# A change to a kernel

A Trainium2 kernel in Tile. Each change is traced through the code before it is run; then its result is given, and at the end why.

## The inputs

From the reference program:

~~~python
kernel_name = 'mk_xattn_ffn_d2_seqx_r4_1a9d7b'
~~~

The reference program's inputs, by name, type and shape:

~~~text
x: float32 [4, 512, 512]
ctx_1024: float32 [4, 512, 256]
L0_xattn_in_proj_w: float32 [512, 256]
L0_xattn_conv_w: float32 [512, 4]
L0_xattn_conv_b: float32 [512]
L0_xattn_x_proj_w: float32 [48, 512]
L0_xattn_dt_proj_w: float32 [512, 16]
L0_xattn_dt_proj_b: float32 [512]
L0_xattn_A_log: float32 [512, 16]
L0_xattn_D: float32 [512]
L0_ffn_gate_weight: float32 [64, 512]
L0_ffn_gate_up_proj: float32 [64, 384, 512]
L0_ffn_down_proj: float32 [64, 512, 192]
L0_ffn_similarity: float32 [64, 64]
L1_xattn_Wq: float32 [512, 2048]
L1_xattn_Wk: float32 [256, 2048]
L1_xattn_Wv: float32 [256, 2048]
L1_xattn_Wo: float32 [2048, 512]
L1_xattn_gq: float32 [128]
L1_xattn_gk: float32 [128]
L1_ffn_w1: float32 [2048, 512]
L1_ffn_w2: float32 [512, 2048]
~~~

## The kernel

This version passes the check below. Parts that the changes do not touch are left out, as marked.

~~~python
from contextlib import ExitStack
import concourse.bass as bass
import concourse.tile as tile
from concourse import mybir
from concourse._compat import with_exitstack
from concourse.masks import make_identity
F32 = mybir.dt.float32
F16 = mybir.dt.float16
BF16 = mybir.dt.bfloat16
I16 = mybir.dt.int16
I32 = mybir.dt.int32
U32 = mybir.dt.uint32
# ... lines 13 to 17 left out
P = 128
B, S, DM = 4, 512, 512
NT = B * S // P
NC = DM // P
CTX = 256
EPS = 1e-5
DS, DC, DR = 16, 4, 16
NG = 4
E, TOPK, SEL, FI = 64, 8, 4, 192
THRESH = 0.5
FL = FI - P
FIRST, THREE = ((96, 4), (64, 16), (32, 42)), 42
ROOM = [2 * P + next((m for m, end in FIRST if i < end), 0) for i in range(E)]
BASE = [2 * i + min(i, THREE) for i in range(E + 1)]
ROWS = [sum(ROOM[:i]) for i in range(E + 1)]
NB = BASE[E]
# ... lines 34 to 39 stand in the diff
class Common:
    def __init__(self, tc, pool):
        nc = tc.nc
        self.tc, self.nc = tc, nc
        self.ident = pool.tile([P, P], F32, name="ident")
        make_identity(nc, self.ident)
        self.ones = pool.tile([P, P], F32, name="ones")
        nc.vector.memset(self.ones, 1.0)
def rsqrt(nc, pool, out, v, tag):
    shape = list(out.shape)
    r = pool.tile(shape, F32, name=f"rs_r_{tag}", tag=f"rs_r_{tag}")
    t = pool.tile(shape, F32, name=f"rs_t_{tag}", tag=f"rs_t_{tag}")
# ... lines 52 to 57 left out
def layernorm_stats(nc, pool, xs, tag):
    n = len(xs)
    mv = pool.tile([P, n, 2], F32, name=f"mv_{tag}", tag=f"mv_{tag}")
    for i, x in enumerate(xs):
        st = pool.tile([P, 6], F32, name=f"st_{tag}", tag=f"st_{tag}")
# ... lines 63 to 65 left out
    nc.vector.tensor_scalar(ve, mv[:, :, 1], EPS, None, ALU.add)
# ... lines 67 to 69 left out
class Plan:
    def __init__(self):
        self.steps = []
    def at(self, time, f, *a):
        self.steps.append((time, len(self.steps), f, a))
    def run(self):
        for *_, f, a in sorted(self.steps, key=lambda x: x[:2]):
            f(*a)
class Gate:
    W = E + SEL
    def __init__(self, cm, x_all, w, dr, const, work, row, psum):
        self.cm, self.x_all, self.dr = cm, x_all, dr
        self.work, self.row, self.psum = work, row, psum
        nc = self.nc = cm.nc
        self.gwT = const.tile([P, NC, E], F32, name="gwT")
        nc.sync.dma_start(self.gwT, w["gate_wT"].rearrange("(c p) e -> p c e", p=P))
        self.four = const.tile([P, TOPK], F32, name="four")
        nc.vector.memset(self.four, 2.0)
        self.half = const.tile([P, 1], F32, name="ghalf")
        nc.vector.memset(self.half, -0.5)
        self.s = {}
    def stats(self, t):
        nc = self.nc
        sts = self.work.tile([P, 6], F32, name="g_st")
        nc.vector.bn_stats(sts, self.x_all[:, t, :])
# ... lines 95 to 97 left out
        nc.gpsimd.tensor_scalar(ve, mv[:, 1:2], EPS, None, ALU.add)
# ... lines 99 to 101 left out
    def norm(self, t):
        nc = self.nc
        mv, rstd = self.s[t]
        xn = self.s[t] = self.row("xn")
        nc.vector.tensor_scalar(xn, self.x_all[:, t, :], mv[:, 0:1], rstd, ALU.subtract, ALU.mult)
        nc.sync.dma_start(self.dr["xn"][t * P:(t + 1) * P, :], xn)
    def turn(self, t):
        xn = self.s[t]
        pt = self.s[t] = self.psum([P, NC, P], "g_pt", t)
        for c in range(NC):
            self.nc.tensor.transpose(pt[:, c, :], xn[:, c * P:(c + 1) * P], self.cm.ident)
    def logits(self, t):
        nc = self.nc
        xT = self.row("xT").rearrange("p (c t) -> p c t", c=NC)
        nc.scalar.copy(xT, self.s[t])
        pl = self.s[t] = self.psum([P, E], "g_pl", t)
        for c in range(NC):
            nc.tensor.matmul(pl, xT[:, c, :], self.gwT[:, c, :], start=c == 0, stop=c == NC - 1)
    def exps(self, t):
# ... lines 121 to 124 left out
        z = self.s[t] = self.work.tile([P, 3, self.W], F32, name="g_z")
        nc.gpsimd.memset(z[:, 0, E:], 2.0)
        nc.scalar.activation(z[:, 0, 0:E], pl, AF.Exp, bias=nmx)
    def top(self, t):
        nc = self.nc
        z = self.s.pop(t)
        top = self.work.tile([P, TOPK], F32, name="g_top")
        nc.vector.max(top, z[:, 0, 0:E])
        nc.vector.match_replace(z[:, 1, 0:E], top, z[:, 0, 0:E], -1.0)
        nc.vector.tensor_copy(self.four[:, 0:SEL], top[:, 0:SEL])
        nc.vector.match_replace(z[:, 2, :], self.four, z[:, 0, :], -1.0)
        nc.gpsimd.memset(z[:, 1, E:], 0.0)
        nc.sync.dma_start(self.dr["z"][t], z)
        return z
    STEPS = "stats", "norm", "turn", "logits", "exps", "top"
@with_exitstack
def ssm_phase(ctx, cm, x_all, w, kv, dr):
    tc, nc = cm.tc, cm.nc
    pool = {n: ctx.enter_context(tc.tile_pool(name=f"a_p{n}", bufs=n)) for n in (1, 2, 3, 4, 5, 6)}
    cp = ctx.enter_context(tc.tile_pool(name="a_const", bufs=1))
    small = ctx.enter_context(tc.tile_pool(name="a_small", bufs=2))
    dp = ctx.enter_context(tc.tile_pool(name="a_dram", bufs=1, space=DRAM))
    ps = ctx.enter_context(tc.tile_pool(name="a_ps", bufs=1, space=PSUM))
    py = ctx.enter_context(tc.tile_pool(name="a_py", bufs=1, space=PSUM))
    pda = ctx.enter_context(tc.tile_pool(name="a_pda", bufs=2, space=PSUM))
    KC = CTX // P
    NP = DS // 2
    R = 64
    def load_x(b):
        nc.sync.dma_start(x_all[:, b * NC:(b + 1) * NC, :],
                          w["x"][b * S:(b + 1) * S, :].rearrange("(c p) d -> p c d", p=P))
    winT = pool[4].tile([P, KC, DM], F32, name="winT", tag="bb")
    nc.sync.dma_start(winT, w["in_proj_wT"].rearrange("(k p) e -> p k e", p=P))
    vecs = {}
    for n, shape in (("conv_w", [P, NC, DC]), ("conv_b", [P, NC]), ("D", [P, NC])):
        t = vecs[n] = cp.tile(shape, F32, name=f"v_{n}")
# ... lines 161 to 165 left out
    for at, rows_ in ((slice(0, DR), slice(0, DR)), (slice(R // 2, R), slice(DR, DR + 2 * DS))):
        nc.scalar.dma_start(xpT[:, :, at],
                            w["x_proj_wT"][:, rows_].rearrange("(c p) k -> p c k", p=P))
    dtT = cp.tile([DR + 1, DM], F32, name="dtT")
# ... lines 170 to 175 left out
    bc_dram = dp.tile([B, R // 2, S], F32, name="bc_dram")
    wcv_dram = dp.tile([P, KC, DC, DM], F32, name="wcv_dram")
    st = {}
    def load_ctx(b, again=False):
        t = pool[2].tile([P, KC, S + DC - 1], F32, name="ctxb")
        nc.vector.memset(t[:, :, 0:DC - 1], 0.0)
        nc.sync.dma_start(t[:, :, DC - 1:],
                          w["ctxT"][:, b * S:(b + 1) * S].rearrange("(k p) s -> p k s", p=P))
# ... lines 184 to 186 left out
        st[b] = dict(ctx=t, w=[], u=[], gz=[], delta=[], du=[], bb=[], cb=[],
                     mv=small.tile([P, NC, 2], F32, name="mv"))
    def load_wcv(b, c):
        t = pool[2].tile([P, KC, DC, P], F32, name="wcvc")
        nc.sync.dma_start(t, wcv_dram[:, :, :, c * P:(c + 1) * P])
        st[b]["w"].append(t)
    def conv(b, c, parts):
        s = st[b]
        if 0 in parts:
            s["pin"] = ps.tile([P, S], F32, name="pin")
        for i in parts:
            k, j = divmod(i, DC)
            nc.tensor.matmul(s["pin"], s["w"][c][:, k, j, :], s["ctx"][:, k, j:j + S], start=i == 0,
                             stop=i == KC * DC - 1)
    def take_conv(b, c):
        u = pool[6].tile([P, S], F32, name="u")
        nc.scalar.activation(u, st[b]["pin"], AF.Identity, bias=vecs["conv_b"][:, c:c + 1])
        st[b]["u"].append(u)
    def conv_0(c):
        s = st[0]
        pin = (ps if c % 2 else py).tile([P, S], F32, name="pin0", tag="pa" if c % 2 else "yT")
        for k in range(KC):
            nc.tensor.matmul(pin, winT[:, k, c * P:(c + 1) * P], s["ctx"][:, k, DC - 1:],
                             start=k == 0, stop=k == KC - 1)
        xin = pool[2].tile([P, S + DC - 1], F32, name="xin", tag="wcvc")
        nc.gpsimd.memset(xin[:, 0:DC - 1], 0.0)
        nc.scalar.copy(xin[:, DC - 1:], pin)
        u = pool[6].tile([P, S], F32, name="u")
        nc.vector.tensor_scalar(u, xin[:, DC - 1:], vecs["conv_w"][:, c, DC - 1:],
                                vecs["conv_b"][:, c:c + 1], ALU.mult, ALU.add)
        for j in range(DC - 1):
# ... lines 218 to 221 left out
    def fold():
        cw = pool[4].tile([P, DC, DM], F32, name="cw", tag="cb")
        nc.sync.dma_start(cw, w["conv_wT"].unsqueeze(0).to_broadcast([P, DC, DM]))
        for k, tag in enumerate(("bb", "cb")):
            t = pool[4].tile([P, DC, DM], F32, name=f"wcv{k}", tag=tag)
            nc.gpsimd.tensor_tensor(t, winT[:, k:k + 1, :].to_broadcast([P, DC, DM]), cw,
# ... lines 228 to 232 left out
    def stats(b, c):
        sts = small.tile([P, 6], F32, name="st_a")
        nc.vector.bn_stats(sts, x_all[:, b * NC + c, :])
        nc.vector.bn_aggr(st[b]["mv"][:, c, :], sts)
    def norm(b):
        s = st[b]
        ve = small.tile([P, NC], F32, name="ve_a")
        nc.gpsimd.tensor_scalar(ve, s["mv"][:, :, 1], EPS, None, ALU.add)
        s["rstd"] = small.tile([P, NC], F32, name="rstd_a")
        nc.gpsimd.tensor_tensor(s["rstd"], ve, half, ALU.pow)
        s["nmr"] = small.tile([P, NC], F32, name="nmr")
        nc.gpsimd.tensor_tensor(s["nmr"], s["mv"][:, :, 0], s["rstd"], ALU.mult)
        nc.gpsimd.tensor_scalar(s["nmr"], s["nmr"], -1.0, None, ALU.mult)
    def silu_gz(b):
        s = st[b]
        for c in range(NC):
            gz = pool[5].tile([P, S], F32, name="gz")
            nc.scalar.activation(gz, x_all[:, b * NC + c, :], AF.Silu, bias=s["nmr"][:, c:c + 1],
                                 scale=s["rstd"][:, c:c + 1])
            s["gz"].append(gz)
    def project(b):
        pd = st[b]["pd"] = ps.tile([R, S], F32, name="pd", tag="pa")
        for c in range(NC):
            nc.tensor.matmul(pd, xpT[:, c, :], st[b]["u"][c], start=c == 0, stop=c == NC - 1)
    def take_project(b):
        xd = st[b]["xd"] = pool[1].tile([R, S], F32, name="xd")
        nc.scalar.activation(xd, st[b]["pd"], AF.Identity, bias=cm.ident[0:R, DR:DR + 1])
        nc.sync.dma_start(bc_dram[b], xd[R // 2:, :])
    def rows(b, g):
        for name, row in (("bb", g * NG), ("cb", DS + g * NG)):
            t = pool[4].tile([P, NG, S], F32, name=name, tag=name)
            nc.sync.dma_start(
                t, bc_dram[b, row:row + NG, :].unsqueeze(0).to_broadcast([P, NG, S]))
            st[b][name].append(t)
    def steps_a(b, c):
        s = st[b]
        pdt = s["pdt"] = ps.tile([P, S], F32, name="pdt", tag="pa")
        nc.tensor.matmul(pdt, dtT[:, c * P:(c + 1) * P], s["xd"][0:DR + 1, :], start=True,
                         stop=True)
        e, wt = (pool[1].tile([P, S], F32, name=n) for n in ("e", "wt"))
        s["e"], s["wt"] = e, wt
        nc.scalar.activation(e, pdt, AF.Abs)
        nc.scalar.activation(e, e, AF.Exp, scale=-1.0)
        nc.scalar.activation(wt, e, AF.Identity, bias=cm.ones[:, 0:1])
    def steps_ln(b):
        s = st[b]
        s["ln"] = (pool[5].tile([P, S], F32, name="ln", tag="gz") if b == 0 else
                   ps.tile([P, S], F32, name="ln", tag="pin"))
        nc.scalar.activation(s["ln"], s["wt"], AF.Ln)
    def steps_b(b, c):
        s = st[b]
        e, wt, ln = s["e"], s["wt"], s["ln"]
        nc.vector.scalar_tensor_tensor(e, wt, 1.0, e, ALU.subtract, ALU.subtract)
# ... lines 286 to 293 left out
    VT = H // HG * (S // P)
    pvs, wvs = {}, {}
    def load_wv(n):
        g = n // (S // P) % (H // HG)
        cols = slice(g * HG * HD, (g + 1) * HG * HD)
        wvs[n // (S // P)] = t = pool[2].tile([P, KC, HG * HD], F32, name="Wv")
        nc.sync.dma_start(t, w["Wv"][:, cols].rearrange("(k p) e -> p k e", p=P))
    def values(b, n, Wv):
        g, kc = divmod(n, S // P)
        pv = pvs[b, n] = ps.tile([P, HG * HD], F32, name="pv")
        at = slice(DC - 1 + kc * P, DC - 1 + (kc + 1) * P)
        for k in range(KC):
            nc.tensor.matmul(pv, st[b]["ctx"][:, k, at], Wv[:, k, :], start=k == 0,
# ... lines 307 to 313 stand in the diff
    dBus, dAs, hcs, yTs = {}, {}, {}, {}
    def inputs(q):
        if q < len(seq):
            b, c, i = seq[q]
            j = i % 2 * 2
            dBus[q] = pool[3].tile([P, 2, S], F32, name="dBu")
            nc.gpsimd.tensor_tensor(dBus[q], st[b]["bb"][i // 2][:, j:j + 2, :],
                                    st[b]["du"][c].unsqueeze(1).to_broadcast([P, 2, S]), ALU.mult)
    def decays(q):
        if q < len(seq):
            b, c, i = seq[q]
            dAs[q] = pda.tile([P, 2, S], F32, name="dA")
            for j in range(2):
                n = 2 * i + j
                nc.scalar.activation(dAs[q][:, j, :], st[b]["delta"][c], AF.Exp,
                                     scale=negA[:, c, n:n + 1])
    def scan(q):
# ... lines 331 to 334 left out
        dA, dBu = dAs.pop(q), dBus.pop(q)
# ... lines 336 to 340 left out
    def turn_onto(yT, t, first, last):
        for lc in range(NC):
            nc.tensor.matmul(yT[:, lc, :], t[:, lc * P:(lc + 1) * P], cm.ident,
                             is_transpose=True, start=first and lc == 0, stop=last,
                             skip_group_check=True)
    def sums(q):
# ... lines 347 to 351 left out
        hc = hcs.pop(q)
# ... lines 353 to 356 left out
    def direct(b, c):
        st[b]["Du"] = pool[1].tile([P, S], F32, name="Du")
        nc.scalar.activation(st[b]["Du"], st[b]["u"][c], AF.Copy, scale=vecs["D"][:, c:c + 1])
    def gate(b, c):
        s = st[b]
        pg = ps.tile([P, NC, P], F32, name="pgz", tag="pa")
        for lc in range(NC):
            nc.tensor.transpose(pg[:, lc, :], s["gz"][c][:, lc * P:(lc + 1) * P], cm.ident)
        s["pgz"] = pg
    def take_gate(b, c):
        s = st[b]
        s["gzT"] = pool[1].tile([P, NC, P], F32, name="gzT")
        nc.scalar.copy(s["gzT"], s["pgz"])
    def result(b, c):
        t = pool[1].tile([P, NC, P], F32, name="yg")
        nc.vector.tensor_tensor(t, yTs.pop((b, c)), st[b]["gzT"], ALU.mult)
        xv = x_all[:, b * NC:(b + 1) * NC, c * P:(c + 1) * P]
        nc.gpsimd.tensor_tensor(xv, xv, t, ALU.add)
    def ahead(b, s):
# ... lines 376 to 390 left out
        if s in (22, 24, 26, 28):
            steps_b(b, (s - 22) // 2)
        if s in (20, 22, 24, 26):
            steps_a(b, (s - 20) // 2)
        if s in (21, 23, 25, 27):
            steps_ln(b)
        if s == 28:
            silu_gz(b)
        if s == 20 and b + 1 < B:
            start(b + 1)
        if s == 20 and b + 1 == B:
# ... lines 402 to 416 stand in the diff
        load_wcv(b, 1)
    load_ctx(0)
    load_x(0)
    for c in range(NC):
        conv_0(c)
    fold()
    project(0)
    take_project(0)
    for g in range(DS // NG):
        rows(0, g)
    for b in range(1, B):
        load_x(b)
    for c in range(NC):
        stats(0, c)
    norm(0)
    steps_a(0, 0)
    steps_ln(0)
    steps_b(0, 0)
    decays(0)
    inputs(0)
    inputs(1)
    start(1)
    load_wv(0)
# ... lines 440 to 445 stand in the diff
        scan(q)
        if i == 3:
            direct(b, c)
        if q == 0:
            silu_gz(0)
        if q in (4, 6, 13):
            steps_b(0, len(st[0]["du"]))
        if q in (2, 4, 11):
            steps_a(0, len(st[0]["du"]))
        if q in (3, 5, 12):
            steps_ln(0)
        late = 6 if c == NC - 1 or q < NP else 1
        if i == late + 1:
            take_gate(b, c)
        if b + 1 < B:
# ... lines 461 to 468 stand in the diff
            values((b + 1) % B, q % SL // 2, wvs[q // 8])
# ... lines 470 to 476 stand in the diff
@with_exitstack
def moe_phase(ctx, cm, x_all, w, kv, dr, out):
    tc, nc = cm.tc, cm.nc
    keep = ctx.enter_context(tc.tile_pool(name="b_keep", bufs=1))
    dp = ctx.enter_context(tc.tile_pool(name="b_dram", bufs=1, space=DRAM))
    y_dram = dp.tile([ROWS[E], DM], F32, name="y_dram")
    z_dram = dp.tile([NOV * P, DM], F32, name="z_dram")
    r = dict(wk=keep.tile([P, NT, TOPK], F32, name="wk"),
             pos=keep.tile([P, NT, TOPK], I32, name="pos"),
             tok=keep.tile([P, 3, E], I32, name="tok"),
             widx=keep.tile([P, E], I32, name="widx"),
# ... lines 488 to 491 left out
    with ExitStack() as es:
        more = es.enter_context(tc.tile_pool(name="b_more", bufs=1))
        with tc.manual_schedule():
            route(cm, x_all, w, kv, dr, r, more)
        experts(cm, w, kv, dr, y_dram, r, tern, more)
        many = nc.values_load(r["many"][0:1, 0:1], min_val=0, max_val=NOV)
        with tc.If(many > 0):
            rest(cm, x_all, w, dr["xn"], z_dram, r, many)
    with tc.manual_schedule():
        attend(cm, x_all, w, kv, y_dram, r["wk"], r["pos"], tern, out)
@with_exitstack
def combine(ctx, cm, x_all, y_dram, wk, pos):
    gp = ctx.enter_context(cm.tc.tile_pool(name="b_comb", bufs=8))
    for t in range(NT):
        for k in range(TOPK):
            combine_slot(cm, gp, x_all, y_dram, wk, pos, t, k)
def combine_slot(cm, pool, x_all, y_dram, wk, pos, t, k):
    nc = cm.nc
    yg = gather(nc, pool, "yg", DM, y_dram[:, :], pos[:, t, k:k + 1])
    nc.vector.scalar_tensor_tensor(x_all[:, t, :], yg, wk[:, t, k:k + 1], x_all[:, t, :],
                                   ALU.mult, ALU.add)
@with_exitstack
def route(ctx, cm, x_all, w, kv, dr, r, more):
    tc, nc = cm.tc, cm.nc
    cp = ctx.enter_context(tc.tile_pool(name="r_const", bufs=1))
    p2 = ctx.enter_context(tc.tile_pool(name="r_p2", bufs=2))
    ps = ctx.enter_context(tc.tile_pool(name="r_ps", bufs=1, space=PSUM))
    pt2 = ctx.enter_context(tc.tile_pool(name="r_pt", bufs=2, space=PSUM))
    vec, gp, act, pe = nc.vector, nc.gpsimd, nc.scalar, nc.tensor
    plan = Plan()
    LOW, SL = 11, TOPK
    HALF = NT // 2
    c = {}
    def small_psum(shape, dtype=F32):
        return ps.tile(shape, dtype, name="psmall")
    def consts():
        def iota(shape, name, pattern, base=0, mult=0, dtype=I32, pool=cp):
            t = pool.tile(shape, dtype, name=name)
            gp.iota(t, pattern=pattern, base=base, channel_multiplier=mult)
            return t
        def cast(t, name, dtype=F32):
            f = cp.tile(list(t.shape), dtype, name=name)
            act.copy(f, t)
# ... lines 535 to 538 left out
        c["col"] = iota([P, 3, E, SL], "col", [[1, 3], [16, E], [0, SL]], dtype=I16)
        c["lin"] = iota([P, P, SL], "lin", [[1, P], [0, SL]], dtype=I16)
        c["bias"] = cast(iota([1, HALF, E], "bias_i", [[0, HALF], [1 << LOW, E]]), "bias", BF16)
        c["ones"] = cp.tile([P, P], F16, name="ones16")
        vec.memset(c["ones"], 1.0)
        c["onesb"] = cp.tile([1, P], BF16, name="onesb")
        vec.memset(c["onesb"], 1.0)
        c["ident"] = cast(cm.ident, "ident16", F16)
        before = cp.tile([P, P], F32, name="before")
        gp.affine_select(out=before, in_=cm.ones, pattern=[[1, P]], compare_op=ALU.is_gt, fill=0.0,
                         base=0, channel_multiplier=-1)
        c["before"] = cast(before, "before16", F16)
        gp.affine_select(out=sim, in_=sim, pattern=[[1, E]], compare_op=ALU.not_equal, fill=1.0,
# ... lines 552 to 583 stand in the diff
            vec.tensor_tensor(d, c["prow"][:, a * E:(a + 1) * E], cm.ident[0:E, 0:E], ALU.mult)
            s = cp.tile([E, 1], F32, name=name)
            vec.tensor_reduce(s, d, AX.X, ALU.add)
            return s
        all_c, prim_c = col(0, "all_c"), col(1, "prim_c")
        pm = cp.tile([E, E], F32, name="pm")
        vec.tensor_scalar(pm, c["prow"][:, E:], 0.5, None, ALU.is_ge)
        cand = cp.tile([E, E], F32, name="cand")
        vec.tensor_tensor(cand, sim, pm, ALU.mult)
        vec.tensor_scalar(pm, pm, 1.0, 3e38, ALU.subtract, ALU.mult)
        vec.tensor_tensor(cand, cand, pm, ALU.add)
        best = cp.tile([E, 8], F32, name="best")
# ... lines 596 to 605 left out
        vec.tensor_scalar(mapc, prim_c, 0.5, None, ALU.is_lt)
# ... lines 607 to 616 left out
    def remap(h):
        pm = ps.tile([P, HALF, E], F32, name=f"pc{h}", tag=f"big{h}")
        for t in range(h * HALF, (h + 1) * HALF):
            pe.matmul(pm[:, t % HALF, :], mT[:, t, :], c["map"], start=True, stop=True)
        vec.tensor_scalar(chosen[:, h * HALF:(h + 1) * HALF, :], pm, 1.0, None, ALU.min)
    def ranks(h):
        pr = c["rank", h] = ps.tile([P, HALF, E], F32, name=f"pr{h}", tag=f"big{h}")
        f = "p t e -> p (t e)"
        ch = chosen[:, h * HALF:(h + 1) * HALF, :]
        pe.matmul(pr.rearrange(f), c["onesb"], c["bias"].rearrange(f), start=True, stop=False,
# ... lines 627 to 629 left out
        for t in range((h + 1) * HALF - 1):
            n = min(HALF, (h + 1) * HALF - 1 - t)
            pe.matmul(pr[:, HALF - n:, :], c["ones"], bmid(chosen[:, t, :], n), start=False,
                      stop=t == (h + 1) * HALF - 2, skip_group_check=True)
    codes = r["codes"] = more.tile([P, NT, E], F32, name="codes")
    top = r["top"] = more.tile([P, NT, TOPK], F32, name="slot_codes")
    def code(h):
        at = slice(h * HALF, (h + 1) * HALF)
        vec.scalar_tensor_tensor(codes[:, at, :], c["rank", h], 1.0, chosen[:, at, :], ALU.add,
                                 ALU.mult)
        for t in range(h * HALF, (h + 1) * HALF):
            vec.max(top[:, t, :], codes[:, t, :])
    col = cp.tile([P, NT, TOPK], I16, name="slot_col")
    lin = cp.tile([P, NT, TOPK], I16, name="slot_lin")
    def decode(h):
        at = slice(h * HALF, (h + 1) * HALF)
        v = p2.tile([P, HALF, TOPK], I32, name="v")
        vec.tensor_scalar(v, top[:, at, :], -1.0, None, ALU.add)
        for out, op, by in ((col, ALU.arith_shift_right, 7), (lin, ALU.bitwise_and, P - 1)):
            t = p2.tile([P, HALF, TOPK], I32, name="v2")
            vec.tensor_scalar(t, v, by, None, op)
            vec.tensor_copy(out[:, at, :], t)
    def onehots(t):
        ol = p2.tile([P, P, SL], F16, name="ol")
        vec.tensor_tensor(ol, bmid(lin[:, t, :], P), c["lin"], ALU.is_equal)
        ob = p2.tile([P, 3 * E, SL], F16, name="ob")
        vec.tensor_tensor(ob, bmid(col[:, t, :], 3 * E), c["col"].rearrange("p a e k -> p (a e) k"),
                          ALU.is_equal)
        ot = p2.tile([P, P, SL], F16, name="ot")
        act.activation(ot, ol, AF.Copy, scale=c["tok"][:, t:t + 1])
        c["ot", t], c["ob", t] = ot, ob
    def tokens(t):
        if t == 0:
            c["list"] = pt2.tile([P, 3 * E], F32, name="plist", tag="pt")
        ot, ob = c.pop(("ot", t)), c.pop(("ob", t))
        for k in range(SL):
            pe.matmul(c["list"], ot[:, :, k], ob[:, :, k], start=t == 0 and k == 0,
                      stop=t == NT - 1 and k == SL - 1)
    def totals():
        c["tot"] = small_psum([E, E])
        for t in range(NT):
            pe.matmul(c["tot"], c["ones"][:, 0:E], chosen[:, t, :], start=t == 0, stop=t == NT - 1)
    def places():
        d = p2.tile([E, E], F32, name="diag")
        vec.tensor_tensor(d, c["tot"], cm.ident[0:E, 0:E], ALU.mult)
        cnt = r["count"] = more.tile([E, 1], F32, name="count")
# ... lines 676 to 678 left out
        ks = cp.tile([E, E], F32, name="keys")
# ... lines 680 to 683 left out
        c["at"] = cp.tile([E, E], F16, name="at")
        vec.tensor_scalar(c["at"], c["e"][0:E, :], place, None, ALU.is_equal)
# ... lines 686 to 688 left out
        rows = cp.tile([P, E], F32, name="rows")
        vec.tensor_scalar(rows, pp, float(P), c["lane"], ALU.mult, ALU.add)
        vec.tensor_copy(r["widx"], rows)
    def to_places():
        ls = cp.tile([P, 3, E], F16, name="ls")
        act.copy(ls, c["list"].rearrange("p (a e) -> p a e", a=3))
        pl = ps.tile([E, 3, P], F16, name="plT", tag="big0")
        for a in range(3):
            pe.transpose(pl[:, a, :], ls[:, a, :], c["ident"])
        lT = cp.tile([E, 3, P], F16, name="lT")
        act.copy(lT, pl)
        pk = ps.tile([P, 3, E], F32, name="ptok", tag="big1")
# ... lines 701 to 724 stand in the diff
        plan.at(T + 6 + h * 1.5, ranks, h)
        plan.at(T + 7.5 + h * 4, code, h)
        plan.at(T + 11 + h * 4, decode, h)
    plan.at(T + 8, totals)
    plan.at(T + 10.5, places)
    plan.at(T + 12, weight_rows)
    U = T + 17
    for t in range(NT):
        plan.at(U + 1.7 * t, onehots, t)
# ... lines 734 to 792 stand in the diff
    nc.gpsimd.indirect_dma_start(out=t[0:n, :], out_offset=None, in_=table,
                                 in_offset=bass.IndirectOffsetOnAxis(ap=index, axis=0))
    return t
class Expert:
    def __init__(self, cm, wp, sp, ps, pg, po, w, xn_dram):
        self.cm, self.nc = cm, cm.nc
        self.wp, self.sp, self.ps, self.pg, self.po = wp, sp, ps, pg, po
        self.w, self.xn_dram = w, xn_dram
    def load(self, widx, toks):
        nc, s = self.nc, {}
        s["n"] = [t.shape[0] for t in toks]
        s["xg"] = [gather(nc, self.wp, f"xg{min(j, 1)}", DM, self.xn_dram[:, :], t)
                   for j, t in enumerate(toks)]
        s["wg"] = gather(nc, self.wp, "wg", NC * 2 * FI, self.w["gate_up"], widx).rearrange(
            "p (c f) -> p c f", c=NC)
        s["wd"] = gather(nc, self.wp, "wd", 2 * DM, self.w["down"], widx).rearrange(
            "p (j h) -> p j h", j=2)
        return s
    def turn_x(self, s):
        nc = self.nc
        s["xT"] = self.sp.tile([P, NC, 3 * P], F32, name="xT")
        for j, n in enumerate(s["n"]):
            pt = self.ps.tile([P, NC, P], F32, name="pt")
            for c in range(NC):
                nc.tensor.transpose(pt[:, c, 0:n], s["xg"][j][0:n, c * P:(c + 1) * P],
                                    self.cm.ident[0:n, 0:n])
            out = s["xT"][:, :, j * P:j * P + n]
            (nc.vector.tensor_copy if j == 1 else nc.scalar.copy)(out, pt[:, :, 0:n])
    def gate_up(self, s):
        nc, n = self.nc, sum(s["n"])
        pgs = []
        for m in range(3):
            pg = self.pg.tile([P, 3 * P], F32, name="pg")
            for c in range(NC):
                nc.tensor.matmul(pg[:, 0:n], s["wg"][:, c, m * P:(m + 1) * P], s["xT"][:, c, 0:n],
# ... lines 828 to 836 left out
        nc.scalar.copy(h[0:FL, 1, 0:n], h[FL:, 1, 0:n])
    def down(self, s, outs):
        nc = self.nc
        pos = []
        for j, n in enumerate(s["n"]):
            po = self.po.tile([P, DM], F32, name="po")
# ... lines 843 to 845 left out
        for j, n in enumerate(s["n"]):
            half = slice(0, FL) if j == 0 else slice(FL, P)
            nc.tensor.matmul(pos[j][0:n, :], s["h"][half, 1, j * P:j * P + n],
                             s["wd"][half, 1, :], start=False, stop=True)
        for j, (n, po, out) in enumerate(zip(s["n"], pos, outs)):
            yo = self.sp.tile([P, DM], F32, name="yo")
            (nc.scalar.copy if j == 1 else nc.vector.tensor_copy)(yo[0:n, :], po[0:n, :])
            nc.sync.dma_start(out, yo[0:n, :])
@with_exitstack
def experts(ctx, cm, w, kv, dr, y_dram, r, tern, more):
    tc, nc = cm.tc, cm.nc
    wp = ctx.enter_context(tc.tile_pool(name="e_w", bufs=4))
    sp = ctx.enter_context(tc.tile_pool(name="e_s", bufs=2))
    ps = ctx.enter_context(tc.tile_pool(name="e_ps", bufs=2, space=PSUM))
    pg = ctx.enter_context(tc.tile_pool(name="e_pg", bufs=3, space=PSUM))
    po = ctx.enter_context(tc.tile_pool(name="e_po", bufs=3, space=PSUM))
    ex = Expert(cm, wp, sp, ps, pg, po, w, dr["xn"])
    tp = ctx.enter_context(tc.tile_pool(name="e_t", bufs=2))
    tasks = slot_tasks(cm, dr, kv, r, more, ps) + tern.tasks(tp, ps)
    st = {}
# ... lines 866 to 869 left out
    def rows(i):
        ends = list(range(ROWS[i], ROWS[i + 1], P)) + [ROWS[i + 1]]
        return zip(ends, ends[1:])
    for i in range(E + 2):
        if i < E:
            st[i] = ex.load(r["widx"][:, i:i + 1],
# ... lines 876 to 879 left out
        if i >= 2:
            ex.down(st.pop(i - 2), [y_dram[r0:r1, :] for r0, r1 in rows(i - 2)])
        while tasks and i >= 2 and done <= (i - 2) / every:
            tasks.pop(0)()
            done += 1
    assert not tasks
def slot_tasks(cm, dr, kv, r, pool, ps):
    nc = cm.nc
    vec, gp, act, pe = nc.vector, nc.gpsimd, nc.scalar, nc.tensor
    c = {}
    codes, chosen = r["codes"], r["chosen"]
    wt = r["weights"] = pool.tile([P, NT, E], F32, name="wt")
    tmp = pool.tile([P, NT, E], F32, name="slot_tmp")
    LOW = 11
    top = pool.tile([P, NT, TOPK], F32, name="slot_top")
    def room_of(out, places, t):
        vec.tensor_scalar(out, places, float(FIRST[0][1]), None, ALU.is_lt)
        vec.tensor_scalar(out, out, float(FIRST[0][0] - FIRST[1][0]), float(2 * P), ALU.mult,
                          ALU.add)
        for (m, end), less in zip(FIRST[1:], [m for m, _ in FIRST[2:]] + [0]):
            vec.tensor_scalar(t, places, float(end), float(m - less), ALU.is_lt, ALU.mult)
            vec.tensor_tensor(out, out, t, ALU.add)
    def rooms():
# ... lines 903 to 905 left out
        vec.tensor_tensor(nov, r["count"], room, ALU.subtract)
# ... lines 907 to 909 left out
        first = c["first"] = pool.tile([E, 1], F32, name="s_first")
        vec.tensor_scalar(first, place, float(2 * P), None, ALU.mult)
        for (m, end), less in zip(FIRST, [m for m, _ in FIRST[1:]] + [0]):
            vec.tensor_scalar(t, place, float(end), float(m - less), ALU.min, ALU.mult)
            vec.tensor_tensor(first, first, t, ALU.add)
# ... lines 915 to 920 left out
        vec.tensor_tensor(first, first, e, ALU.subtract)
    def many():
        pp = ps.tile([1, 1], F32, name="pmany", tag="pt")
        pe.matmul(pp, r["nov"], cm.ones[0:E, 0:1], start=True, stop=True)
        vec.tensor_copy(r["many"], pp)
    def row(name):
        d = pool.tile([E, E], F32, name="s_diag")
        vec.tensor_scalar(d, cm.ident[0:E, 0:E], c[name], None, ALU.mult)
        pp = ps.tile([P, E], F32, name="prow", tag="pt")
        pe.matmul(pp, cm.ones[0:E, :], d, start=True, stop=True)
        c[name] = pool.tile([P, E], F32, name=f"s_{name}_row")
        vec.tensor_copy(c[name], pp)
    def load():
        nc.sync.dma_start(wt, dr["z"][:, :, 0, 0:E].rearrange("t p e -> p t e"))
    def weigh(n):
        if n == 0:
            vec.tensor_tensor(wt, wt, r["m48"][:, :, 0, :], ALU.mult)
        elif n == 1:
            s = pool.tile([P, NT], F32, name="s_sum")
            vec.tensor_reduce(s, wt, AX.X, ALU.add)
            vec.tensor_scalar(s, s, 1e-12, None, ALU.max)
            vec.reciprocal(s, s)
            vec.tensor_tensor(wt, wt, s.unsqueeze(2).to_broadcast([P, NT, E]), ALU.mult)
    def remap(q):
        at = slice(q * NC, (q + 1) * NC)
        pt = ps.tile([E, NC, P], F32, name="pwT", tag="pt")
        for j in range(NC):
            pe.transpose(pt[:, j, :], wt[:, q * NC + j, :], cm.ident)
        wT = pool.tile([E, NC, P], F32, name="s_wT")
        act.copy(wT, pt)
# ... lines 951 to 953 left out
        act.copy(wt[:, at, :], pw)
    def inside(n):
# ... lines 956 to 959 left out
        elif n == 2:
            vec.tensor_tensor(codes, codes, bmid(c["first"], NT), ALU.add)
        elif n == 3:
            vec.tensor_tensor(codes, codes, tmp, ALU.mult)
    def tops(q):
        for t in range(q * NC, (q + 1) * NC):
            vec.max(top[:, t, :], codes[:, t, :])
    def weight(k):
        vec.tensor_tensor(tmp, codes, top[:, :, k:k + 1].to_broadcast([P, NT, E]), ALU.is_equal)
        vec.tensor_tensor(tmp, tmp, wt, ALU.mult)
        vec.tensor_reduce(r["wk"][:, :, k:k + 1], tmp, AX.X, ALU.add)
    def finish():
        f = pool.tile([P, NT, TOPK], F32, name="s_f")
        vec.tensor_scalar(f, top, 0.5, None, ALU.is_ge)
        vec.tensor_tensor(r["wk"], r["wk"], f, ALU.mult)
        vec.tensor_scalar(f, top, -1.0, 0.0, ALU.add, ALU.max)
        vec.tensor_copy(r["pos"], f)
    def key_norms(n):
        cols = B * H * (S // P)
        if n == 0:
            c["rk"] = pool.tile([P, cols], F32, name="krk")
            nc.sync.dma_start(c["rk"], kv["ms"][:, :])
            h = pool.tile([P, 1], F32, name="khalf")
            gp.memset(h, -0.5)
            gp.tensor_tensor(c["rk"], c["rk"], h.to_broadcast([P, cols]), ALU.pow)
            return
        pt = ps.tile([P, P], F32, name="kpt", tag="pt")
        pe.transpose(pt, c["rk"][:, (n - 1) * P:n * P], cm.ident)
        rows = pool.tile([P, P], F32, name="krows")
        act.copy(rows, pt)
        nc.sync.dma_start(kv["r"][(n - 1) * P:n * P, :], rows)
    calls = [(load,), (rooms,), (many,), (row, "limit"), (row, "first"), (weigh, 0), (weigh, 1)]
# ... lines 992 to 997 left out
def rest(ctx, cm, x_all, w, xn_dram, z_dram, r, many):
    tc, nc = cm.tc, cm.nc
    vec, gp = nc.vector, nc.gpsimd
    cp = ctx.enter_context(tc.tile_pool(name="o_const", bufs=1))
    p2 = ctx.enter_context(tc.tile_pool(name="o_p2", bufs=2))
    shape = [P, NT, TOPK]
    def iota(shape, name, pattern, mult=0, dtype=F32):
# ... lines 1005 to 1017 left out
    with tc.tile_pool(name="o_ps", bufs=1, space=PSUM) as ps:
# ... lines 1019 to 1042 left out
        vec.tensor_scalar(v, r["top"], -1.0, None, ALU.add)
# ... lines 1044 to 1046 left out
        ef, inner, over, wo, row = (cp.tile(shape, F32, name=f"o_{n}")
# ... lines 1048 to 1061 left out
        vec.tensor_scalar(inner, r["top"], 0.5, None, ALU.is_ge)
# ... lines 1063 to 1103 left out
    wp = ctx.enter_context(tc.tile_pool(name="o_w", bufs=1))
    ps = ctx.enter_context(tc.tile_pool(name="o_eps", bufs=1, space=PSUM))
    pg = ctx.enter_context(tc.tile_pool(name="o_pg", bufs=3, space=PSUM))
    ex = Expert(cm, wp, wp, ps, pg, ps, w, xn_dram)
    with tc.For_i(0, many, 1) as i:
        at = wp.tile([P, 2], I32, name="o_at")
# ... lines 1110 to 1116 left out
class Ternary:
    def __init__(self, cm, keep, w):
        self.cm, self.w = cm, w
        self.out = [keep.tile([P, NC * DH], BF16, name=f"w{n}") for n in (1, 2)]
        self.mean = [keep.tile([P, 1], F32, name=f"wmean{n}") for n in (1, 2)]
        self.identb = keep.tile([P, P], BF16, name="identb")
        self.part = [keep.tile([P, NC], F32, name=f"part{n}") for n in (1, 2)]
        self.ws = [keep.tile([P, 1], F32, name=f"ws{n}") for n in (1, 2)]
    def tasks(self, pool, ps):
        cm, nc = self.cm, self.cm.nc
        def load(n, c):
            t = pool.tile([P, DH], F32, name="wf")
            src = self.w[f"w{n + 1}T"].rearrange("(c p) o -> c p o", p=P)
            if n == 0:
                nc.sync.dma_start(t, src[c])
            else:
                nc.sync.dma_start(t.rearrange("p (k o) -> p k o", k=NC),
                                  src[c * NC:(c + 1) * NC].rearrange("k p o -> p k o"))
            return t
# ... lines 1136 to 1160 left out
def attend(ctx, cm, x_all, w, kv, y_dram, wk, pos, tern, out):
    tc, nc = cm.tc, cm.nc
    pool = {n: ctx.enter_context(tc.tile_pool(name=f"c_p{n}", bufs=n)) for n in (1, 2, 3, 4, 7)}
    small = ctx.enter_context(tc.tile_pool(name="c_small", bufs=3))
# ... lines 1165 to 1169 left out
    KB = S // P
# ... lines 1171 to 1175 left out
    xnTs, st = {}, {}
# ... lines 1177 to 1180 left out
        for _ in range(n):
# ... lines 1182 to 1184 left out
        for _ in range(n):
# ... lines 1186 to 1197 left out
        st[name, t] = mv, rstd
    def normed(t, name):
        mv, rstd = st.pop((name, t))
        xn = st[name, t] = pool[1].tile([P, DM], F32, name=f"xn_{name}")
        nc.vector.tensor_scalar(xn, x_all[:, t, :], mv[:, 0:1], rstd, ALU.subtract, ALU.mult)
        return xn
    def turn_x(t):
        xn = st.pop(("c", t))
# ... lines 1206 to 1222 left out
    def load_kv(n):
        if n < len(heads):
            b, g, h = heads[n]
            kT = pool[3].tile([HD, S], F32, name="kT")
            nc.sync.dma_start(kT, kv["k"][b, g * HG + h])
            rk = pool[2].tile([HD, S], F32, name="rk")
            first = (b * H + g * HG + h) * KB
# ... lines 1230 to 1234 left out
    def norm_k(n):
        if n < len(heads):
            kT, rk = ks[n]
            nc.gpsimd.tensor_tensor(kT, kT, rk, ALU.mult)
            ks[n] = kT
    def queries(b, g, i):
# ... lines 1241 to 1245 left out
        sq = pool[1].tile([P, HG, HD], F32, name="sq")
        nc.scalar.activation(sq, pq, AF.Square)
        s["q"] = pq, sq
    def norm_q(b, g):
        pq, sq = st[b, g]["q"]
        ms = small.tile([P, HG], F32, name="qms")
# ... lines 1252 to 1269 left out
    def scores(n, i):
        b, g, h = heads[n]
        pscore = psc.tile([P, S], F32, name="psc")
        nc.tensor.matmul(pscore, st[b, g]["qT"][:, h, i * P:(i + 1) * P], ks[n],
                         start=True, stop=True)
        mx = small.tile([P, 1], F32, name="mx")
        nc.vector.tensor_reduce(mx, pscore, AX.X, ALU.max, negate=True)
        e = pool[3].tile([P, S], F32, name="e")
        tot = small.tile([P, 1], F32, name="tot")
        nc.scalar.activation(e, pscore, AF.Exp, bias=mx, accum_out=tot)
        es[n, i] = e, tot
    def weights(n, i):
        e, tot = es[n, i]
        nc.vector.reciprocal(tot, tot)
        nc.vector.tensor_scalar(e, e, tot, None, ALU.mult)
    def turn(n, i):
        if i == 0:
            eTs[n] = pool[1].tile([P, KB, S], F32, name="eT")
        e, _ = es.pop((n, i))
# ... lines 1289 to 1327 left out
    def ffn_x(t):
        xn = normed(t, "d")
        mx = small.tile([P, 1], F32, name="mxa")
        nc.vector.tensor_reduce(mx, xn, AX.X, ALU.max, apply_absolute_value=True)
# ... lines 1332 to 1337 left out
    def ffn_xT(t):
        de, xq = ff.pop(t)
        xT = pool[1].tile([P, NC, P], BF16, name="Tx")
        turn_b(xT, xq, NC, "x")
        ff[t] = de, xT
    def ffn_up(t):
        de, xT = ff.pop(t)
# ... lines 1345 to 1366 left out
        at = slice(n * CH, (n + 1) * CH)
# ... lines 1368 to 1384 left out
    def store(t):
        nc.sync.dma_start(out[t * P:(t + 1) * P, :], ff.pop(t))
# ... lines 1387 to 1389 left out
    last = len(groups) - 1
# ... lines 1391 to 1407 left out
        at = n % H
# ... lines 1409 to 1490 left out
    def first(i):
# ... lines 1492 to 1527 left out
def whole(ctx, tc, io):
    nc = tc.nc
    keep = ctx.enter_context(tc.tile_pool(name="keep", bufs=1))
    x_all = keep.tile([P, NT, DM], F32, name="x_all")
    cm = Common(tc, keep)
    dp = ctx.enter_context(tc.tile_pool(name="kv", bufs=1, space=DRAM))
    kv = dict(v=dp.tile([B, H // HG, P, S // P, HG * HD], F32, name="v_dram"),
              k=dp.tile([B, H, HD, S], F32, name="k_dram"),
              ms=dp.tile([P, B * H * (S // P)], F32, name="ms_dram"),
              r=dp.tile([B * H * (S // P), P], F32, name="r_dram"))
    dr = dict(xn=dp.tile([B * S, DM], F32, name="xn_dram"),
# ... lines 1539 to 1542 left out
def kernel(**inputs):
# ... lines 1544 to 1551 left out
    cols = np.r_[0:FI, FI + P:2 * FI, FI:FI + P]
# ... lines 1553 to 1589 left out
~~~

## The check

Each version is built for the chip and then run in the instruction-level simulator with its race detector on. The run must end, and the outputs must be finite and agree with the reference within bounds. A version can fail by a data race, a semaphore race, a deadlock, NaN or inf, wrong values, a read of memory that it has not written, or a refusal by the build. The simulator fills memory that was never written with NaN and refuses most reads of bytes that still belong to an earlier tile. Tile gives a tile its slot at its first write; tiles of one tag take their slots in the order in which the code first writes them, while other ready work may be reordered; a deadlock over slots is found when the kernel is built.

## Change 1, to the kernel above

~~~diff
--- before.py
+++ after.py
@@ -34,6 +34,8 @@
 NOV = (B * S * TOPK - (P + 1)) // P
 H, HD = 16, 128
 HG = 4
+KEYS_EARLY = [(b, h) for g in range(H // HG) for b in (B - 1, 0)
+              for h in range(g * HG, (g + 1) * HG) if b or h < 8]
 DH = 2048
 RESET = 1e30
 MAGIC = 12582912.0
@@ -307,7 +309,7 @@
                              stop=k == KC - 1)
     def take_values(b, n):
         g, kc = divmod(n, S // P)
-        v = pool[1].tile([P, HG * HD], F32, name="v")
+        v = pool[2].tile([P, HG * HD], F32, name="v")
         nc.scalar.copy(v, pvs.pop((b, n)))
         nc.sync.dma_start(kv["v"][b, g, :, kc, :], v)
     seq = [(b, c, i) for b in range(B) for c in range(NC) for i in range(NP)]
@@ -402,15 +404,20 @@
             load_ctx(0, again=True)
         if s in (26, 28, 30, 31):
             rows(b, (26, 28, 30, 31).index(s))
-    router = Gate(cm, x_all, w, dr, cp, cp,
-                  lambda n: pool[1].tile([P, DM], F32, name=f"g_{n}",
-                                         tag={"xn": "e", "xT": "wt"}[n]),
-                  lambda shape, name, t: ps.tile(shape, F32, name=name,
-                                                 tag="pin" if t % NC == NC - 1 else "pa"))
-    def scores(b, s):
-        for j, first in enumerate((3, 9, 12, 15)):
-            if 0 <= s - first < len(Gate.STEPS):
-                getattr(router, Gate.STEPS[s - first])(b * NC + j)
+    keys = Keys(cm, w, kv, cp, small, lambda n: pool[1].tile([P, S], F32, name=f"k_{n}",
+                                                             tag={"sq": "e", "kT": "wt"}[n]),
+                lambda shape, name: ps.tile(shape, F32, name=name,
+                                            tag={"pk": "pin", "kpss": "pa"}[name]),
+                lambda b: (st[b]["ctx"], DC - 1), lambda: pool[2].tile([P, KC, HG * HD], F32,
+                                                                       name="k_w", tag="wcvc"))
+    jobs = list(KEYS_EARLY)
+    chunks = list(dict.fromkeys(h // HG for _, h in jobs))
+    def some_keys(s):
+        if s not in (1, 5, 9, 13, 17, 21, 24, 30):
+            b, h = jobs.pop(0)
+            keys.task(b, h)
+            if jobs and jobs[0][1] // HG != h // HG and chunks:
+                keys.load(chunks.pop(0))
     def start(b):
         load_ctx(b)
         load_wcv(b, 0)
@@ -440,6 +447,7 @@
     SL = NC * NP
     for q, (b, c, i) in enumerate(seq):
         inputs(q + 2)
+        keys.evict()
         decays(q + 1)
         if i == 2 and q > 2:
             result(*seq[q - 3][:2])
@@ -461,8 +469,8 @@
             ahead(b + 1, q % SL)
         if i == late:
             gate(b, c)
-        if b > 0:
-            scores(b - 1, q % SL)
+        if b == B - 2 and q % SL in (18, 22):
+            keys.load(chunks.pop(0))
         if q % 8 == 2 and q + 8 < len(seq):
             load_wv(q // 2 + 4)
         if q % SL % 2 == 0:
@@ -470,7 +478,12 @@
         else:
             take_values((b + 1) % B, q % SL // 2)
         sums(q - 1)
+        if b == B - 1:
+            some_keys(q % SL)
     sums(len(seq) - 1)
+    assert not jobs
+    keys.squares()
+    keys.take()
     result(B - 1, NC - 1)
 def bmid(ap, n):
     return ap.unsqueeze(1).to_broadcast([ap.shape[0], n, ap.shape[1]])
@@ -552,32 +565,35 @@
                          base=0, channel_multiplier=-1)
         c["lanes"] = cp.tile([E, P], F16, name="lanes")
         act.copy(c["lanes"], c["lane"][0:E, :].to_broadcast([E, P]))
-    zs = cp.tile([P, NT - NC, 3, Gate.W], F32, name="zs")
-    nc.sync.dma_start(zs, dr["z"][0:NT - NC].rearrange("t p a e -> p t a e"))
     sim = cp.tile([E, E], F32, name="sim")
     nc.sync.dma_start(sim, w["similarity"])
     router = Gate(cm, x_all, w, dr, cp, p2, lambda n: p2.tile([P, DM], F32, name=f"g_{n}"),
                   lambda shape, name, t: pt2.tile(shape, F32, name=name, tag="pt"))
-    keys = Keys(cm, w, kv, cp, p2, ps)
+    ctxT = cp.tile([P, CTX // P, B * S], F32, name="k_ctx")
+    nc.sync.dma_start(ctxT, w["ctxT"].rearrange("(k p) s -> p k s", p=P))
+    turns = [0]
+    def key_psum(shape, name):
+        turns[0] += name == "pk"
+        return ps.tile(shape, F32, name=name, tag=f"pk{turns[0] % 2}" if name == "pk" else name)
+    keys = Keys(cm, w, kv, cp, p2, lambda n: p2.tile([P, S], F32, name=f"k_{n}"), key_psum,
+                lambda b: (ctxT, b * S),
+                lambda: p2.tile([P, CTX // P, HG * HD], F32, name="k_w"))
     m48 = r["m48"] = more.tile([P, NT, 2, E], F16, name="m48")
     mT = cp.tile([E, NT, P], F16, name="mT")
-    def mask(t, n, z):
-        for a in range(2):
-            vec.tensor_scalar(m48[:, t:t + n, a, :], z[:, :, 1 + a, 0:E], 0.0, None, ALU.is_lt)
-    def count(ts):
-        if "prow" not in c:
+    def mask(t):
+        z = router.top(t)
+        vec.tensor_scalar(m48[:, t], z[:, 1:, 0:E], 0.0, None, ALU.is_lt)
+    def count(t):
+        if t == 0:
             c["prow"] = small_psum([E, 2 * E])
-        for t in ts:
-            pe.matmul(c["prow"], c["ones"][:, 0:E], m48[:, t].rearrange("p a e -> p (a e)"),
-                      start=t == 0, stop=t == NT - 1)
-    def turn_mask(h, ts):
-        if ("mT", h) not in c:
+        pe.matmul(c["prow"], c["ones"][:, 0:E], m48[:, t].rearrange("p a e -> p (a e)"),
+                  start=t == 0, stop=t == NT - 1)
+        h, i = divmod(t, HALF)
+        if i == 0:
             c["mT", h] = ps.tile([E, HALF, P], F16, name=f"pm{h}", tag=f"big{h}")
-        for t in ts:
-            pe.transpose(c["mT", h][:, t % HALF, :], m48[:, t, 0, :], c["ident"])
-    def take_mask(h, ts):
-        at = slice(ts[0] % HALF, ts[-1] % HALF + 1)
-        act.copy(mT[:, ts[0]:ts[-1] + 1, :], c["mT", h][:, at, :])
+        pe.transpose(c["mT", h][:, i, :], m48[:, t, 0, :], c["ident"])
+    def take_mask(h):
+        act.copy(mT[:, h * HALF:(h + 1) * HALF, :], c["mT", h])
     def mapping():
         def col(a, name):
             d = p2.tile([E, E], F32, name="diag")
@@ -701,24 +717,31 @@
         for a in range(3):
             pe.matmul(pk[:, a, :], lT[:, a, :], c["at"], start=True, stop=True)
         vec.tensor_copy(r["tok"], pk)
-    early = list(range(NT - NC))
-    late = list(range(NT - NC, NT))
+    PACE = 3
+    jobs = [(b, h) for g in range(H // HG) for b in range(B) for h in range(g * HG, (g + 1) * HG)
+            if (b, h) not in KEYS_EARLY]
+    left = [sum(h // HG == g for _, h in jobs) for g in range(H // HG)]
+    keys.load(0)
+    keys.load(1)
+    def some_keys():
+        b, h = jobs.pop(0)
+        keys.evict()
+        keys.task(b, h)
+        g = h // HG
+        left[g] -= 1
+        if left[g] == 0 and g + 2 < H // HG:
+            keys.load(g + 2)
     plan.at(0.1, consts)
-    for j, t in enumerate(late):
+    for t in range(NT):
         for name, d in zip(Gate.STEPS, (0, 2, 2.7, 3.8, 5.5, 7.2)):
             if name == "top":
-                plan.at(3 * j + d, lambda t=t: mask(t, 1, router.top(t).unsqueeze(1)))
+                plan.at(PACE * t + d, mask, t)
             else:
-                plan.at(3 * j + d, getattr(router, name), t)
-    plan.at(1, mask, 0, NT - NC, zs)
-    plan.at(6, count, early)
-    plan.at(6, turn_mask, 0, early[:HALF])
-    plan.at(7, turn_mask, 1, early[HALF:])
-    plan.at(8.6, take_mask, 0, early[:HALF])
-    T = 17.5
-    plan.at(T, count, late)
-    plan.at(T, turn_mask, 1, late)
-    plan.at(T + 0.6, take_mask, 1, early[HALF:] + late)
+                plan.at(PACE * t + d, getattr(router, name), t)
+        plan.at(PACE * t + 8.4, count, t)
+        if t % HALF == HALF - 1:
+            plan.at(PACE * t + 8.6, take_mask, t // HALF)
+    T = PACE * (NT - 1) + 8.4
     plan.at(T + 0.7, mapping)
     for h in range(2):
         plan.at(T + 4 + h * 0.7, remap, h)
@@ -734,59 +757,70 @@
         plan.at(U + 1.7 * t + 3, tokens, t)
     V = U + 1.7 * NT + 4
     plan.at(V, to_places)
-    n = B * H
-    for i in range(n):
-        plan.at(0.5 + (V - 1) * i / n if i < n // 2 else V + 1 + i, keys.task, i)
-    plan.at(V + 2 * n, keys.store)
+    times = [PACE * t + 3.3 for t in range(1, NT, 2)]
+    times += [T + 0.8 + 3.5 * i for i in range(int((V - T) / 3.5))]
+    times += [V + 1 + i for i in range(len(jobs) - len(times))]
+    for time in times:
+        plan.at(time, some_keys)
     plan.run()
+    keys.evict()
+    keys.squares()
+    keys.take()
 class Keys:
     KC = CTX // P
     KB = S // P
-    def __init__(self, cm, w, kv, const, p2, ps):
+    def __init__(self, cm, w, kv, const, small, row, psum, ctx, weights):
         nc = cm.nc
-        self.cm, self.nc, self.w, self.kv, self.p2, self.ps = cm, nc, w, kv, p2, ps
+        self.cm, self.nc, self.w, self.kv = cm, nc, w, kv
+        self.small, self.row, self.psum, self.ctx, self.weights = small, row, psum, ctx, weights
         gains = const.tile([HD, 2], F32, name="gains")
         nc.sync.dma_start(gains[:, 0:1], w["gq"])
         nc.sync.dma_start(gains[:, 1:2], w["gk"])
         self.gkq = const.tile([HD, 1], F32, name="gkq")
         nc.gpsimd.tensor_tensor(self.gkq, gains[:, 0:1], gains[:, 1:2], ALU.mult)
         nc.gpsimd.tensor_scalar(self.gkq, self.gkq, HD ** -0.5, None, ALU.mult)
-        self.ms = const.tile([P, B * H * self.KB], F32, name="kms")
-        self.ctx, self.last = {}, None
-    def task(self, i):
-        nc, w = self.nc, self.w
-        b, h = divmod(i, H)
-        if h == 0:
-            t = self.ctx[b] = self.p2.tile([P, self.KC, S], F32, name="k_ctx")
-            nc.sync.dma_start(t, w["ctxT"][:, b * S:(b + 1) * S].rearrange("(k p) s -> p k s",
-                                                                           p=P))
-        wk = self.p2.tile([P, self.KC, HD], F32, name="k_w")
-        nc.sync.dma_start(wk, w["Wk"][:, h * HD:(h + 1) * HD].rearrange("(k p) e -> p k e", p=P))
-        pk = self.ps.tile([HD, S], F32, name="pk", tag=f"pk{i % 2}")
+        self.wk = {}
+        self.pk = self.sq = self.pss = None
+    def load(self, g):
+        t = self.wk[g] = self.weights()
+        self.nc.sync.dma_start(t, self.w["Wk"][:, g * HG * HD:(g + 1) * HG * HD].rearrange(
+            "(k p) e -> p k e", p=P))
+    def task(self, b, h):
+        self.squares()
+        ctx, at = self.ctx(b)
+        pk = self.psum([HD, S], "pk")
+        cols = slice(h % HG * HD, (h % HG + 1) * HD)
         for k in range(self.KC):
-            nc.tensor.matmul(pk, wk[:, k, :], self.ctx[b][:, k, :], start=k == 0,
-                             stop=k == self.KC - 1)
-        self.squares()
-        sq = self.p2.tile([HD, S], F32, name="ksq")
-        nc.scalar.activation(sq, pk, AF.Square)
-        kT = self.p2.tile([HD, S], F32, name="kTs")
-        nc.scalar.activation(kT, pk, AF.Copy, scale=self.gkq)
-        nc.sync.dma_start(self.kv["k"][b, h], kT)
-        self.last = i, sq
+            self.nc.tensor.matmul(pk, self.wk[h // HG][:, k, cols], ctx[:, k, at:at + S],
+                                  start=k == 0, stop=k == self.KC - 1)
+        self.pk = b, h, pk
+    def evict(self):
+        self.take()
+        if self.pk is None:
+            return
+        b, h, pk = self.pk
+        sq, kT = self.row("sq"), self.row("kT")
+        self.nc.scalar.activation(sq, pk, AF.Square)
+        self.nc.scalar.activation(kT, pk, AF.Copy, scale=self.gkq)
+        self.nc.sync.dma_start(self.kv["k"][b, h], kT)
+        self.pk, self.sq = None, (b * H + h, sq)
     def squares(self):
-        nc = self.nc
-        if self.last is None:
+        if self.sq is None:
             return
-        i, sq = self.last
-        pss = self.ps.tile([P, self.KB], F32, name="kpss")
+        i, sq = self.sq
+        pss = self.psum([P, self.KB], "kpss")
         for j in range(self.KB):
-            nc.tensor.matmul(pss[:, j:j + 1], sq[:, j * P:(j + 1) * P], self.cm.ones[:, 0:1],
-                             start=True, stop=True)
-        nc.scalar.activation(self.ms[:, i * self.KB:(i + 1) * self.KB], pss, AF.Copy, bias=EPS,
-                             scale=1.0 / HD)
-    def store(self):
-        self.squares()
-        self.nc.sync.dma_start(self.kv["ms"][:, :], self.ms)
+            self.nc.tensor.matmul(pss[:, j:j + 1], sq[:, j * P:(j + 1) * P], self.cm.ones[:, 0:1],
+                                  start=True, stop=True)
+        self.sq, self.pss = None, (i, pss)
+    def take(self):
+        if self.pss is None:
+            return
+        i, pss = self.pss
+        ms = self.small.tile([P, self.KB], F32, name="k_ms")
+        self.nc.scalar.activation(ms, pss, AF.Copy, bias=EPS, scale=1.0 / HD)
+        self.nc.sync.dma_start(self.kv["ms"][:, i * self.KB:(i + 1) * self.KB], ms)
+        self.pss = None
 def gather(nc, pool, name, width, table, index):
     n = index.shape[0]
     t = pool.tile([P, width], F32, name=name)
~~~

### Trace

**1. The hunks, in order.**
- `KEYS_EARLY`: a constant list of (b, h) pairs.
- `take_values`: tag `v` moves from `pool[1]` to `pool[2]`, one more 2 KiB slot.
- The SSM `router` and `scores` are replaced by a `Keys` object. Its PSUM tags are `pin` (for `pk`) and `pa` (for `kpss`). Its SBUF tags are `e`, `wt` and `wcvc`, plus `small`. New names: `jobs`, `chunks`, `some_keys`.
- SSM loop: `keys.evict()` near the top of each trip, `keys.load` at b = 2 and s = 18, 22, `some_keys` at the bottom for b = 3. A tail follows the loop.
- `route`: `zs` is removed, `ctxT` and grouped `k_w` are added, and `mask`, `count` and `take_mask` become per tile for all 16.
- The route plan: `PACE`, the remaining jobs, and a tail.
- `Keys` is split into `load`, `task`, `evict`, `squares` and `take`. `ms` now goes to DRAM four columns at a time.

**2. Job count in the SSM phase.** `for b in (B - 1, 0)` with `if b or h < 8` gives b=3 all 16 heads and b=0 heads 0 to 7, 24 in all. The order is (3,0..3), (0,0..3), (3,4..7), (0,4..7), (3,8..11), (3,12..15). `some_keys` runs on 32 − 8 = 24 values of s. The last value, s = 31, is not in the skip tuple, so the 24th job (3,15) is issued there. `assert not jobs` holds.

**3. Weight chunks.** `chunks` is [0,1,2,3]. Chunks 0 and 1 load at b=2, s=18 and s=22. Chunk 2 loads after job 8, the last user of chunk 0; chunk 3 loads after job 16, the last user of chunk 1. Each tile is 2·512·4 = 4096 B, equal to a `wcvc` tile of 2·4·128·4 B. The convolutions that read the older `wcvc` tiles sit partly in left-out lines of `ahead`. The printed `steps_a` at s = 20 needs the projection, so every conv is issued before the s=22 load. The s=18 load takes the slot of chunk c=2, whose exact conv time is not printed.

**4. Context tiles.** `ctxb` has two slots and the order is 0, 1, 2, 3, 0 again. During b=3 the live pair is 3 and 0 again, which is what `st[b]["ctx"]` needs. `values` for (b+1)%4 = 0 already depends on the second load. `DC - 1` as the base matches the padding.

**5. Does `kpss` on the single `pa` slot block against `pgz`?** For b=3, `late` is 1 for c<3 and 6 for c=3. Gates are therefore issued at s = 1, 9, 17, 30 and taken at s = 2, 10, 18, 31. A `kpss` write at a gate step would wait for a later `take_gate`. The tuple `(1, 5, 9, 13, 17, 21, 24, 30)` skips exactly those four. At s=1 `evict` first takes the outstanding `pss`, then the gate is written. At s=2 `take_gate` precedes `some_keys`. No cycle there.

**6. `pin`, `e`, `wt`.** The last other users are `steps_ln(3)` and `steps_b(3, …)`, issued at b=2, s ≤ 28. The first `pk` comes at b=3, s=0. Each `task` calls `squares` before its own matmul, and each `evict` calls `take` before reading `pk`, so one slot per tag suffices within the loop.

**7. Last trips of the state machine.**
- s=29: `task` for job 23, (3,14), sets `self.pk`.
- s=30: `evict` takes the older `pss`, reads `pk`, stores k for (3,14) and sets `self.sq`. No task.
- s=31: `evict` finds `pss` and `pk` both None. `task(3, 15)` runs `squares` for (3,14), which leaves `sq` None and sets `pss`. It then writes `pk` and sets `self.pk = (3, 15, pk)`.
- Loop ends, then `sums(len(seq) - 1)`, `keys.squares()`, `keys.take()`.

`squares` returns at once because `sq` is None. `take` stores the ms columns of (3,14). Does anything evict (3,15)? `evict` is called only after `inputs(q + 2)`, and no trip follows. The route tail has `keys.evict()` before `keys.squares()`; this tail does not. `sums` has left-out lines, but they are unchanged and the new `keys` object is not part of the old code.

**8. Can route make up for it?** Its `jobs` filter has `if (b, h) not in KEYS_EARLY`, and (3,15) is in the list. Its `Keys` is a new object with `self.pk = None`. So `kv["k"][3, 15]` is never written. Nor are ms columns 63·4 = 252 to 255 of `kv["ms"]`.

**9. Who reads those bytes?** In `experts`, `key_norms(0)` does `nc.sync.dma_start(c["rk"], kv["ms"][:, :])` over all 256 columns, then raises them to −0.5. Later `load_kv` reads `kv["k"][b, g * HG + h]` for b=3, h=15. Both reads touch DRAM tile bytes without a writer. With NaN fill, the `dma_start` in `key_norms` reads NaN. This holds on any schedule.

**10. Route counts.** There are 40 jobs; `left` = 8, 8, 12, 12. T = 53.4, V = 101.6, times 8 + 13 + 19 = 40. The tail evicts, squares and takes. PSUM: `psmall`, `big0`, `big1`, `pk0`, `pk1`, `kpss` plus two `pt` make 8 banks.

**11. Masks.** `z[:, 1:, 0:E]` is [P, 2, E], the shape of `m48[:, t]`. `count(t)` at 3t+8.4 follows `mask` at 3t+7.2. `take_mask` at 3t+8.6 follows the eighth transpose. All 16 tiles now write `dr["z"]` and `dr["xn"]` before the expert phase reads them.

**12. Space in route.** Changes in bytes per partition: +16384 (`ctxT`) − 8192 (old `k_ctx`) − 9792 (`zs`) + 8192 − 2048 (`k_w`) − 1024 (`kms`), about +3.5 KiB before small items. The total cannot be formed from the printed lines.

**13. Weighing.** The dropped eviction of (3,15) is certain. A build refusal over space is only possible. The first consequence is the read of unwritten ms columns in `key_norms`; NaN follows from the same bytes, so a report worded as NaN is the near alternative. The forecast is failure by reading DRAM that was never written.

Verdict before the run: it reads memory that it has not written, or goes out of bounds (chance of passing: 4 in 100).

### Result

The version produced NaN or inf.

~~~text
NonfiniteError: ms_dram_70 has 512 nan elements, 1.5625%
~~~

## Trying a fix

Steps 7 and 8 found this fault. `ms_dram_70` is `kv["ms"]`, 128 by 256; its 512 NaN elements, 1.5625%, are the four columns of the one head (3,15). The tail needs `keys.evict()` before `keys.squares()`, which also supplies `kv["k"][3, 15]`.

~~~diff
--- before.py
+++ after.py
@@ -483,4 +483,5 @@
     sums(len(seq) - 1)
     assert not jobs
+    keys.evict()
     keys.squares()
     keys.take()
~~~

The new call takes (3,14), reads the last `pk`, stores its key and sets `sq`; the next two calls then write columns 252 to 255. It allocates on the existing tags `e` and `wt`, whose former tiles have had their last uses issued, and `pa` is free after `take_gate` and `take`. No space is added. The remaining risk is a later value fault or race that the NaN hid. Chance of passing: 88 in 100.

The patched version passed the check.

The pass confirms that the missing drain call was the whole failure in the simulator; the patched version was not run on a chip. The patch cures the fault: it issues the eviction that the loop never reached, and gives up no overlap and no part of the change.

## Why change 1 failed

The deciding rule comes from the code: each stage that a loop leaves for its next trip must still be called for the last item after the loop. Before the change, `task` evicted its own `pk`, so only the squares lagged, and `store` drained them. On a chip the failing version leaves that head's keys and norms as whatever the DRAM held, so its attention could be wrong (not run).

The trace in hindsight. Steps 7 to 9 decide the case. The outcome was named as a read of unwritten memory, while the message reports NaN; step 13 held that as the "near alternative".

Step 5 is false twice. "skips exactly those four": the tuple skips eight values, 1, 5, 9, 13, 17, 21, 24 and 30, the four gate steps among them. "At s=1 `evict` first takes the outstanding `pss`": at s = 1 `pss` is None, because the first job at s = 0 had no squares to issue.

Step 1 is false in one item. It says that `take_mask` becomes per tile. `take_mask(h)` copies a half of eight tiles and is planned only at `t % HALF == HALF - 1`, as step 11 has it; only `mask` and `count` are per tile.

Step 3 left the time of the c = 2 convolution to unprinted lines. Step 12 left the space total open. The patched version passes, so both doubts are settled, for the simulator.

To carry over. When a loop's work is split into issue, evict and finish calls, follow the last item through the code after the loop and check that each stage it still needs is called there in order, above all when another phase skips that item by a list.
